# A change to a kernel

A Trainium2 kernel in raw Bass. Each change is traced through the code before it is run; then its result is given, and at the end why.

## The inputs

From the reference program:

~~~python
kernel_name = 'mk_recurrent_d1_jaxref_r8_1856e0'
~~~

The reference program's inputs, by name, type and shape:

~~~text
L0_attn_x: float32 [2, 1024, 512]
L0_attn_w_qkv: float32 [1536, 512]
L0_attn_b_qkv: float32 [1536]
L0_attn_w_out: float32 [512, 512]
L0_attn_b_out: float32 [512]
L0_ffn_w_gate: float32 [8, 170, 64]
L0_ffn_w_up: float32 [8, 170, 64]
L0_ffn_w_down: float32 [8, 64, 170]
~~~

## The kernel

This version passes the check below. Parts that the changes do not touch are left out, as marked.

~~~python
import concourse.bass as bass
from concourse import mybir
from contextlib import ExitStack
B, S, D, H = 2, 1024, 512, 32
HD = D // H
T = B * S
P = 128
KT = D // P
CH = 512
NCH = T // CH
TT = CH // P
OC = 8
HO, DO = 1366 // OC, D // OC
HID = OC * HO
HT = -(-HID // P)
GRP = HO // 2
EPS = 1e-5
TRIPLES = [(1, 2, 3), (1, 4, 5), (1, 7, 6), (2, 4, 6), (2, 5, 7), (3, 4, 7), (3, 6, 5)]
QH = 4
NQ = H // QH
QUADS = B * NQ
KB = S // P
ROWS_QK = 3 * HD
ROWS_MAX = ROWS_QK + 3
ROWS_ALL = ROWS_MAX + 2
HALF = P // 2
PAIRS = QH // 2
M_SCALE = 2.0 ** 15
SLOTS = 3
INV_SCALE = 4.0
X_SCALE = 2.0 ** 8
# ... lines 32 to 34 left out
A_SCALE = 2.0 ** -7
QK_SCALE = A_SCALE / X_SCALE
MASKED = -1.0e9 * INV_SCALE * (W_LARGEST * A_SCALE) ** 2
LOWEST = -3.0e38
# ... lines 39 to 42 left out
    by = [[None] * OC for _ in range(OC)]
    by[0][0] = (0, 1.0)
    for i in range(1, OC):
        by[i][i] = (0, 1.0)
        by[i][0] = (i, 1.0)
        by[0][i] = (i, -1.0)
# ... lines 49 to 54 left out
NQK = 2 * KT
TILES = NQK + TT
LN_STEPS = 4 + 4 + 1 + 4 + 4
NSIG = 3
# ... lines 59 to 62 left out
def max_tiles():
    out = []
    for half in range(2):
        for qb in range(4 * half, KB):
            keys = min(CH, P * (qb + 1) - CH * half)
# ... lines 68 to 73 left out
def masked_tile(qb, k0, keys):
    return k0 + keys == (qb + 1) * P
MRING = 3
# ... lines 77 to 79 left out
ROWS_AT = 5
# ... lines 81 to 88 left out
STEPS = steps()
NST = len(STEPS)
# ... lines 91 to 97 left out
PSLOTS = 5
CONSTS = 15
LATE = [t % SLOTS for t in (QUADS - 3, QUADS - 2)]
FCH = [2, 3, 0, 1]
FTILES = 2 * HT + TT
# ... lines 103 to 108 stand in the diff
        return at, at % MRING
    if u == QUADS:
        return QUADS * NITEM - 1, (QUADS * NITEM - 1) % MRING
    return u * NITEM - 1 + i, (i - 1) % MRING
def interleave(first, ahead, lead):
    main = []
    for n in range(NST):
        if n >= LAG:
            main.append(("products", 0, n - LAG, 4 * COLS[n - LAG]))
        elif not first:
            main.append(("products", -1, NST + n - LAG, 4 * COLS[NST + n - LAG]))
        main += [("scores", 0, (n, pair), COLS[n] + P * len(STEPS[n][1]) * (n in DIAG)) for pair in range(2)]
    items = [(1, i) for i in range(LEAD, NITEM)] if ahead else []
    items += [(2, i) for i in (range(LEAD) if lead else [ROWS_AT])] if ahead else []
    cost = [PARTS_COST if i == ROWS_AT else MAXT[i - (i > ROWS_AT)][3] * MAXT[i - (i > ROWS_AT)][5] + 64 for _, i in items]
    whole, done, out, spent = sum(m[3] for m in main) * (1 if lead else LAST_PACE), 0, [], 0
    for m in main:
        out.append(m[:3])
        done += m[3]
        while items and (spent + cost[0] / 2) * whole <= done * (sum(cost) + spent):
            spent += cost.pop(0)
            out.append(("maximum", *items.pop(0)))
    return out + [("maximum", *x) for x in items]
def work_order():
    early = [(0, i) for i in range(NITEM) if i != ROWS_AT] + [(1, i) for i in range(LEAD)]
    tiles = [(j, p) for j in range(NCH) for p in range(FTILES)]
    order, given = [], 0
    for n, tile in enumerate(tiles):
        order.append(("ffn", *tile))
        due = max(n + 1 - F_FIRST, 0) * len(early) // (len(tiles) - F_FIRST)
        order += [("maximum", *x) for x in early[given:due]]
        given = max(given, due)
    for t in range(QUADS):
        for kind, a, b in interleave(t == 0, t + 1 < QUADS, t + 2 < QUADS):
            if kind == "scores":
# ... lines 144 to 149 stand in the diff
    f32, bf16, f16, i32 = mybir.dt.float32, mybir.dt.bfloat16, mybir.dt.float16, mybir.dt.int32
    ALU, ACT, AX = mybir.AluOpType, mybir.ActivationFunctionType, mybir.AxisListType
    q_scr = nc.dram_tensor("q_scr", [B, 2, D, S], f16, kind="Internal").ap()
    k_scr = nc.dram_tensor("k_scr", [B, 2, D, S], f16, kind="Internal").ap()
    c_scr = nc.dram_tensor("c_scr", [ROWS_MAX - ROWS_QK, PAIRS, S], f16, kind="Internal").ap()
    x_scr = nc.dram_tensor("x_scr", [2, P, 2 * KT * CH], f16, kind="Internal").ap()
    v_scr = nc.dram_tensor("v_scr", [T, D], f32, kind="Internal").ap()
    g_scr = nc.dram_tensor("g_scr", [T, D], f32, kind="Internal").ap()
    o_scr = nc.dram_tensor("o_scr", [B, 2, NQ, P, CH], f32, kind="Internal").ap()
    r_scr = nc.dram_tensor("r_scr", [B, 2, NQ, QH, CH], f32, kind="Internal").ap()
    xf = x.rearrange("b s d -> (b s) d")
    outf = out.rearrange("b s d -> (b s) d")
    top = ExitStack()
    with top:
        def alloc(stack, name, shape, dt):
            return stack.enter_context(nc.sbuf_tensor(name, shape, dt))
        def sem(name):
            return top.enter_context(nc.semaphore(name))
        psum = top.enter_context(nc.psum_tensor("psum", [P, 8, CH], f32))
        banks = [psum[:, i, :] for i in range(8)]
# ... lines 170 to 172 left out
        causal = alloc(top, "causal", [P, 2, P], bf16)
        unit = alloc(top, "unit", [P, 2, P], bf16)
        ahead = alloc(top, "ahead", [P, CH], bf16)
# ... lines 176 to 179 left out
        out_scale = alloc(top, "out_scale", [P, 1], f32)
        gate_half = alloc(top, "gate_half", [P, 1], f32)
        down_half = alloc(top, "down_half", [P, 1], f32)
        OW = alloc(top, "OW", [P, 2, KT, D], f16)
# ... lines 184 to 186 left out
        Vs = [alloc(top, f"Vs{i}", [P, KB, 2 * QH * HD], f32) for i in range(SLOTS)]
        mx = [alloc(top, f"mx{i}", [P, 2, PAIRS, KB], f32) for i in range(2)]
        mx2 = [alloc(top, f"mx2{i}", [P, 2, PAIRS, KB // 2], f32) for i in range(2)]
        mshown = [alloc(top, f"mshown{i}", [P, CH], bf16) for i in range(2)]
        mparts = alloc(top, "mparts", [P, 3, 2, PAIRS * KB], f16)
        mrows = alloc(top, "mrows", [2 * QH * KB, P], f16)
        osum = [alloc(top, f"osum{i}", [P, CH], f32) for i in range(2)]
        N_MG, N_MD, N_HH = KT * 2 * HID // 2, HT * D // 2, HT * CH // 2
        room = alloc(top, "room", [P, N_MG + N_MD + (NSIG + 2) * CH + 2 * N_HH], f32)
        at = [0]
# ... lines 197 to 199 left out
        MG = take(N_MG).bitcast(f16).rearrange("p (t w h) -> p t w h", t=KT, w=2)
# ... lines 201 to 245 left out
        c_rows = alloc(one, "c_rows", [P, (ROWS_MAX - ROWS_QK) * PAIRS * S // P], f16)
        asum = alloc(one, "asum", [P, 3], f32)
        mean = alloc(one, "mean", [P, 3], f32)
        half = alloc(one, "half", [P, 3], f32)
# ... lines 250 to 255 left out
        probs = [alloc(two, f"probs{i}", [P, QH, CH], f32) for i in range(PSLOTS)]
        sums_room = [alloc(two, f"sums_room{i}", [P, KT, CH], f32) for i in range(2)]
        bo_row = alloc(two, "bo_row", [P, D], f32)
        den = alloc(two, "den", [P, NCH, P], f32)
        def chunk_view(x):
            return x.rearrange("p (k t) -> p k t", k=KT)
# ... lines 262 to 267 stand in the diff
        gate = [tail[3]] + late
        v_room = [Vs[i][:].rearrange("p k c -> p (k c)").rearrange("p (t d) -> p t d", d=D) for i in LATE]
        xhalf = [[x[:, t:t + 2, :] for t in (0, 2)] for x in (tail[4], probs[0], probs[1])]
        xhalf.insert(1, v_room)
        xres = [[x[t // 2][:, t % 2, :] for t in range(TT)] for x in xhalf]
# ... lines 273 to 296 left out
        mean_read = sem("mean_read")
# ... lines 298 to 319 left out
        g_stored = [sem(f"g_stored{i}") for i in range(2)]
        q_ones = sem("q_ones")
        v_ones = sem("v_ones")
        stacked = [sem(f"stacked{i}") for i in range(SLOTS)]
        max_filled = sem("max_filled")
        max_read = sem("max_read")
# ... lines 326 to 329 left out
        exp_done = sem("exp_done")
        pv_done = sem("pv_done")
        o_copied = sem("o_copied")
        o_stored = [sem(f"o_stored{i}") for i in range(2)]
        bo_loaded = sem("bo_loaded")
        den_loaded = sem("den_loaded")
        den_done = sem("den_done")
        rec_stored = sem("rec_stored")
        num_loaded = [sem(f"num_loaded{i}") for i in range(NCH)]
# ... lines 339 to 346 stand in the diff
        fin_done = sem("fin_done")
        last_done = sem("last_done")
        fin_stored = sem("fin_stored")
        NTT = 4
        ACT_DOWN = 6
# ... lines 352 to 356 left out
        m_bank = [banks[4], banks[5], banks[7]]
        pv_bank = banks[6]
        f_banks = [banks[i] for i in (6, 0, 2, 1, 3)]
# ... lines 360 to 369 left out
        SIDE_X = [0, 9, 19, 27]
        SIDE_SUM = {2: 4, 3: 13}
        SIDE_W = {n: (5 if n < 3 * KT else 14 - KT) + n - 2 * KT for n in range(2 * KT, NWT)}
        SIDE_MEAN, SIDE_TERN, SIDE_DOWN = 18, 23, 31
# ... lines 374 to 382 left out
        def _(sp):
# ... lines 384 to 419 left out
            def store(t, c):
                sp.wait_ge(o_copied, t * 2 + c + 1)
                sp.dma_start(o_scr[t // NQ, c, t % NQ], osum[c][:]).then_inc(o_stored[c], 16)
            def store_gated(j, t):
                n = j * TT + t
                sp.wait_ge(f_evac, j * FTILES + 2 * HT + t + 1)
                sp.dma_start(g_scr[FCH[j] * CH + t * P:FCH[j] * CH + (t + 1) * P, :], g_stage[n % 2]).then_inc(g_stored[n % 2], 16)
# ... lines 427 to 431 left out
            for t in range(TT):
                sp.dma_start(xin[:, t, :], xf[t * P:(t + 1) * P, :]).then_inc(x_tile_loaded[t], 16)
# ... lines 434 to 439 left out
            for w, src in enumerate((w_gate, w_up)):
                for g in range(2):
                    sp.dma_start(GN[:, w, g], src[:, g * GRP:(g + 1) * GRP, :].rearrange("j p d -> p j d")).then_inc(ffn_loaded, 16)
# ... lines 443 to 447 left out
            for c in range(NCH):
# ... lines 449 to 452 left out
                if c + 2 < NCH:
                    next_x(c + 2)
            sp.wait_ge(c_stored, 16)
            for i in range(2):
                sp.wait_ge(qk_stored[i], 16 + NCH * KT * 16)
                sp.wait_ge(v_stored[i], 16 + NCH * TT // 2 * 16)
            for i in range(SLOTS):
                for u in range(2):
# ... lines 461 to 469 stand in the diff
                        store(t - 1, 1)
                    if n == 6:
                        store(t, 0)
                if w[0] == "maximum" and w[2] == ROWS_AT and w[1] > 0:
                    maximum(w[1] - 1)
                if w[0] == "ffn":
                    if w[2] == 2 * HT - 1 and w[1] < 2:
                        x_again(w[1] + 2)
                    if w[2] > 2 * HT:
# ... lines 479 to 545 stand in the diff
                        sp.wait_ge(fin_done, c * TT + t + 1)
                    else:
                        sp.wait_ge(last_done, t + 1)
                    sp.dma_start(outf[c * CH + t * P:c * CH + (t + 1) * P, :], xres[c][t]).then_inc(fin_stored, 16)
            sp.wait_ge(fin_stored, NCH * TT * 16)
        @block.gpsimd
        def _(pool):
# ... lines 553 to 555 left out
            nc.gpsimd.memset(causal[:], 0.0).then_inc(s_const, 1)
            nc.gpsimd.memset(unit[:], 0.0).then_inc(s_const, 1)
            nc.gpsimd.memset(ones[:], 1.0).then_inc(s_const, 1)
            nc.gpsimd.memset(ahead[:], 0.0).then_inc(s_const, 1)
# ... lines 560 to 567 left out
            pool.dma_start(bv_row[:], b_qkv[2 * D:3 * D].partition_broadcast(P)).then_inc(bias_loaded, 16)
            for u in range(2):
                rows = slice(u * HALF, (u + 1) * HALF)
                pool.wait_ge(s_const, 10 + 2 * u)
                nc.gpsimd.affine_select(out=causal[rows], in_=causal[rows], compare_op=ALU.is_ge, fill=MASKED, base=0,
                                        pattern=[[HALF, 2], [-1, P]], channel_multiplier=1).then_inc(s_const, 1)
                pool.wait_ge(s_const, 11 + 2 * u)
                nc.gpsimd.affine_select(out=unit[rows], in_=unit[rows], compare_op=ALU.not_equal, fill=1.0, base=0,
                                        pattern=[[HALF, 2], [-1, P]], channel_multiplier=1).then_inc(s_const, 1)
            pool.wait_ge(s_const, 14)
            nc.gpsimd.affine_select(out=ahead[:], in_=ahead[:], compare_op=ALU.is_ge, fill=MASKED, base=CH - P,
                                    pattern=[[-1, CH]], channel_multiplier=1).then_inc(s_const, 1)
            primed = [(q3_done, 2), (exp_done, 2), (max_read, MRING), (pv_done, PSLOTS), (m_stacked, 32), (o_stored[0], 16), (o_stored[1], 16)]
            primed += [(x, 16) for x in qk_stored + v_stored]
            for n, (ring, count) in enumerate(primed):
# ... lines 583 to 589 stand in the diff
                    nc.gpsimd.tensor_tensor(qk_stage[m % 2][:, 1, :], rest[m % 2][:], qk_stage[m % 2][:, 0, :], ALU.subtract).then_inc(q3_done, 1)
            for j in range(NCH):
                for t in range(HT):
# ... lines 593 to 598 stand in the diff
                    nc.gpsimd.tensor_tensor(xres[c][t], gate[c][:, t, :], xres[c][t], ALU.add).then_inc(fin_done, 1)
        @block.scalar
        def _(act):
            def root_of(c):
                act.wait_ge(ln_step, c * LN_STEPS + 9)
                nc.scalar.activation(std[:], var_eps[:], ACT.Sqrt).then_inc(std_done, 1)
            def split_x(c, kt):
# ... lines 606 to 608 left out
                nc.scalar.activation(X16[c % 2][:, 0, kt, :], banks[(SIDE_X[c] + kt) % 2], ACT.Identity, scale=X_SCALE).then_inc(xh_done, 1)
            def high_weight(n):
# ... lines 611 to 613 left out
                src = wt_bank(n) if n < 2 * KT else banks[SIDE_W[n] % 2]
                nc.scalar.activation(hi, src, ACT.Identity, scale=wscale[:, og:og + 1]).then_inc(wh_done, 1)
            def squares(og):
                act.wait_ge(w_loaded[og], 16)
                nc.scalar.activation(dump[og], wslot[og].rearrange("p t d -> p (t d)"), ACT.Square, accum_out=wsum[:, 3 + og:4 + og]).then_inc(squared, 1)
            def copy_ternary(n):
                w, jq = divmod(n, 2)
                act.wait_ge(tt_done, n + 1)
                src = banks[(SIDE_TERN + n) % 2].bitcast(bf16)[:, 0:OC * (GRP + 1)].rearrange("p (j g o) -> p j g o", g=2, o=GRP + 1)
                nc.scalar.activation(TTs[:, w, jq * (OC // 2):(jq + 1) * (OC // 2), :].rearrange("p j (g o) -> p j g o", g=2),
                                     src[:, :, :, 0:GRP], ACT.Identity).then_inc(tt_copied, 1)
            def place_down(i):
                for k in range(OC):
                    j, sign = OCT[k][i]
                    rows = slice(DO * (k % 2), DO * (k % 2 + 1))
                    nc.scalar.mul(MDn[rows, k // 2, i, :], dtern[rows, j, :], sign).then_inc(mdn_act, 1)
            def copy_down(m):
                rows = hidden_rows(m)
                act.wait_ge(mdt_done, m + 1)
                nc.scalar.activation(MD[0:rows, m, :], banks[(SIDE_DOWN + m) % 2][0:rows].bitcast(bf16)[:, 0:D], ACT.Identity).then_inc(md_done, 1)
            def sizes():
                act.wait_ge(ffn_loaded, 6 * 16)
                act.wait_ge(asum_done, 1)
                for w in range(2):
                    nc.scalar.activation(gtern[:, w].rearrange("p g j d -> p (g j d)"), GN[:, w].rearrange("p g j d -> p (g j d)"), ACT.Abs,
                                         accum_out=asum[0:GRP, w:w + 1]).then_inc(asum_done, 1)
                nc.scalar.activation(dtern[0:DO].rearrange("p j d -> p (j d)"), DN[0:DO].rearrange("p j d -> p (j d)"), ACT.Abs,
                                     accum_out=asum[0:DO, 2:3]).then_inc(asum_done, 1)
# ... lines 642 to 691 left out
            def exponential(t, n, pair):
                act.wait_ge(s_filled, t * (2 * NST) + 2 * n + pair + 1)
                act.wait_ge(pv_done, t * NST + n + 1)
                nc.scalar.activation(probs[n % PSLOTS][:, 2 * pair:2 * pair + 2, 0:COLS[n]], s_bank[pair][:, :, 0:COLS[n]],
                                     ACT.Exp, scale=exp_scale[:, 0:1]).then_inc(exp_done, 1)
            def copy_out(t, c, n):
                act.wait_ge(pv_done, t * NST + n + 1 + PSLOTS)
                act.wait_ge(o_stored[c], t * 16 + 16)
                nc.scalar.activation(osum[c][:], pv_bank, ACT.Copy).then_inc(o_copied, 1)
            def tangent(j, p):
                tile = j * FTILES + p
                if p < 2 * HT:
                    t = p // 2
                    n, scale = hidden_rows(t), gate_half
                else:
                    t = HT + p - 2 * HT
                    n, scale = P, down_half
                act.wait_ge(f_filled, tile + 1)
                if j * FSIG + t >= NSIG:
                    if t < NSIG:
                        act.wait_ge(f_evac, j * FTILES - NSIG + t + 1)
                    elif t < HT + NSIG:
                        act.wait_ge(hl_done, j * HT + t - NSIG + 1)
                    else:
                        act.wait_ge(f_evac, tile - NSIG + 1)
                nc.scalar.activation(hid[t % NSIG][0:n], f_bank(tile)[0:n], ACT.Tanh, scale=scale[0:n, 0:1]).then_inc(f_sig, 1)
            def high(j, t):
# ... lines 719 to 731 stand in the diff
                    exponential(t, n, pair)
                    if pair == 1 and n == LAG - 2 and t > 0:
# ... lines 734 to 739 stand in the diff
                        high(j, HT - 1)
                    if p >= 2 * HT or p % 2 == 0:
# ... lines 742 to 751 stand in the diff
            meant = [0]
            def link(ins, signal, count):
                count[0] += 1
                ins.then_inc(signal, 1)
                dve.wait_ge(signal, count[0])
            def normalise_x(c, stage):
# ... lines 758 to 769 left out
                if stage == 2:
                    dve.wait_ge(ln_step, base + 8)
                    nc.vector.tensor_scalar(var_eps[:], moments[:, :, 1], EPS, None, ALU.add).then_inc(ln_step, 1)
                if stage == 3:
                    dve.wait_ge(std_done, c + 1)
                    nc.vector.reciprocal(rstd0[:], std[:]).then_inc(ln_step, 1)
                    dve.wait_ge(ln_step, base + 10)
                    nc.vector.tensor_tensor(newton[:, 0], var_eps[:], rstd0[:], ALU.mult).then_inc(ln_step, 1)
                    dve.wait_ge(ln_step, base + 11)
                    nc.vector.scalar_tensor_tensor(out=newton[:, 1], in0=newton[:, 0], scalar=-0.5, in1=rstd0[:],
                                                   op0=ALU.mult, op1=ALU.mult).then_inc(ln_step, 1)
                    dve.wait_ge(ln_step, base + 12)
                    nc.vector.scalar_tensor_tensor(out=rstd[:], in0=newton[:, 1], scalar=1.5, in1=rstd0[:],
                                                   op0=ALU.add, op1=ALU.mult).then_inc(ln_step, 1)
# ... lines 784 to 792 left out
            def low_weight(n):
                og, kt, hi, lo = weight(n)
                dve.wait_ge(wh_done, n + 1)
                src = wt_bank(n) if n < 2 * KT else banks[SIDE_W[n] % 2]
# ... lines 797 to 888 left out
            for c in range(NCH):
                for m in range(NQK):
# ... lines 891 to 909 left out
                    if c + 1 < NCH and m in LN_AT:
                        normalise_x(c + 1, LN_AT.index(m))
                for t in range(TT):
                    values(c, t)
                    if c + 1 < NCH:
# ... lines 915 to 917 left out
            def read_max(t, i):
                at, bank = position(t, i)
                s = t % 2
                dve.wait_ge(max_filled, at + 1)
                if i == ROWS_AT:
                    dve.wait_ge(m_stacked, t * 32)
                    nc.vector.tensor_copy(mrows[:], m_bank[bank][0:2 * QH * KB, 0:P // 2].bitcast(f16)).then_inc(max_read, 1)
# ... lines 925 to 936 stand in the diff
            def parts(t):
                s = t % 2
                dve.wait_ge(max_read, position(t, NITEM - 1)[0] + 1 + MRING)
                back = mx[s][:].rearrange("p u h q -> p (u h) q")[:, :, 4:8]
                nc.vector.tensor_tensor(back, back, mx2[s][:].rearrange("p u h q -> p (u h) q"), ALU.max).then_inc(max_step, 1)
                found = mx[s][:].rearrange("p u h q -> p u (h q)")
                high, low = (mparts[:, 0:2, r, :] for r in range(2))
                dve.wait_ge(max_step, t * MSTEP + 1)
                nc.vector.tensor_scalar(high, found, -1.0 / M_SCALE, None, ALU.mult).then_inc(max_step, 1)
                dve.wait_ge(max_step, t * MSTEP + 2)
                nc.vector.scalar_tensor_tensor(out=low, in0=found, scalar=-1.0 / M_SCALE, in1=high, op0=ALU.mult,
                                               op1=ALU.subtract).then_inc(max_step, 1)
            def gated(j, p):
# ... lines 950 to 953 left out
                if p < 2 * HT and p % 2:
                    dve.wait_ge(f_filled, tile + 1)
                    dve.wait_ge(f_evac, tile)
                    nc.vector.scalar_tensor_tensor(out=held, in0=f_bank(tile)[0:n], scalar=H_SCALE / 2, in1=held, op0=ALU.mult, op1=ALU.mult).then_inc(f_evac, 1)
                    return
                dve.wait_ge(f_sig, j * FSIG + t + 1)
                if t < HT:
                    nc.vector.scalar_tensor_tensor(out=held, in0=held, scalar=1.0, in1=f_bank(tile)[0:n], op0=ALU.add, op1=ALU.mult).then_inc(f_evac, 1)
                    return
                d = j * TT + t - HT
# ... lines 964 to 1022 stand in the diff
                if k >= 2:
                    pe.wait_ge(*SIDES[k - 2])
                return banks[k % 2]
            def transpose_x(c, kt):
                if kt == 0:
                    pe.wait_ge(ln_step, (c + 1) * LN_STEPS)
                bank = side(SIDE_X[c] + kt)
                for t in range(TT):
                    last = nc.tensor.transpose(bank[:, t * P:(t + 1) * P], xin[:, t, kt * P:(kt + 1) * P], identf[:])
                last.then_inc(xt_done, 1)
            def transpose_weight(n):
# ... lines 1034 to 1036 left out
                elif kt == 0:
                    pe.wait_ge(w_loaded[og], 16)
                if n >= 2 * KT:
                    bank = side(SIDE_W[n])
                else:
                    bank = wt_bank(n)
                    if n > KT:
                        pe.wait_ge(wl_done, n - KT)
                for t in range(TT):
                    last = nc.tensor.transpose(bank[:, t * P:(t + 1) * P], wslot[og][:, t, kt * P:(kt + 1) * P], identf[:])
                last.then_inc(wt_done, 1)
            def sum_squares(og):
# ... lines 1049 to 1051 left out
                bank = banks[7] if og < 2 else side(SIDE_SUM[og])
                columns = [(0, 1, 2, 3, 7), (4, 8), (5, 9), (6,)][og]
                for i in columns:
                    last = nc.tensor.matmul(bank[:, og:og + 1], ones[:], wsum[:, i:i + 1], start=(i == columns[0]), stop=(i == columns[-1]))
                last.then_inc(sum_done, 1)
# ... lines 1057 to 1063 left out
            def query_key(c, m):
                cols = slice(m * P, (m + 1) * P)
                bank = ring_bank(c * TILES + m)
# ... lines 1067 to 1117 left out
            for c in range(NCH):
# ... lines 1119 to 1133 left out
                for t in range(TT):
# ... lines 1135 to 1140 left out
                    elif t < TT - 1:
                        transpose_x(c + 1, t + 1)
            def fill_max(t, i):
                at, bank = position(t, i)
                s = t % SLOTS
                if i == 0:
                    if t == 0:
                        pe.wait_ge(q_ones, SLOTS * 2 * 16)
                        pe.wait_ge(evac_done, NCH * TILES)
                    pe.wait_ge(stacked[s], stack_uses(t))
                pe.wait_ge(max_read, at + 1)
                if i == ROWS_AT:
                    if t == 1:
                        pe.wait_ge(parts_filled, 1)
                    pe.wait_ge(max_step, t * MSTEP)
                    nc.tensor.transpose(m_bank[bank][0:3 * QH * KB, 0:P // 2].bitcast(f16), mparts[:].rearrange("p u r n -> p (u r n)"), ident16[:]
# ... lines 1157 to 1172 stand in the diff
                s = t % SLOTS
                if n == 0 and pair == 0:
                    if t == 0:
                        pe.wait_ge(f_evac, NCH * FTILES)
                    pe.wait_ge(m_stacked, t * 32 + 64)
                pe.wait_ge(exp_done, t * (2 * NST) + 2 * n + pair + 1)
                for kb, at, cols in blocks:
                    for u in range(2):
                        rows = slice(u * HALF, u * HALF + ROWS_ALL)
                        last = nc.tensor.matmul(s_bank[pair][:, u, at:at + cols], Ks[s][rows, pair, kb * P:(kb + 1) * P],
                                                Qs[s][rows, pair, (c + 1) * CH - cols:(c + 1) * CH], start=(at == 0), stop=n not in DIAG)
                if n in DIAG:
                    apart = max(blocks[-1][1] // P, 1)
                    for r in range(2):
                        for u in range(2):
                            half = slice(u * HALF, (u + 1) * HALF)
                            squares = s_bank[pair][:, u, :].rearrange("p (a q) -> p a q", q=P)[:, 0:(len(blocks) - 1) * apart + 1:apart, r * HALF:(r + 1) * HALF]
                            last = nc.tensor.matmul(squares, causal[half, r], unit[half, 0, 0:HALF].unsqueeze(1).to_broadcast([HALF, len(blocks), HALF]),
                                                    start=False, stop=(r == 1))
                last.then_inc(s_filled, 1)
            def products(t, n):
                c, blocks = STEPS[n]
                s = t % SLOTS
                if t == 0 and n == 0:
                    pe.wait_ge(v_ones, SLOTS)
                pe.wait_ge(exp_done, t * (2 * NST) + 2 * n + 2 + 2)
                if blocks[0][0] == 0 and not (t == 0 and c == 0):
                    pe.wait_ge(o_copied, t * 2 + c)
                for kb, at, cols in blocks:
                    for h in range(QH):
                        last = nc.tensor.matmul(pv_bank[32 * h:32 * h + 32, CH - cols:CH], Vs[s][:, kb, h::QH],
                                                probs[n % PSLOTS][:, h, at:at + cols], start=(kb == 0), stop=(kb == 4 * c + 3))
                last.then_inc(pv_done, 1)
            def ffn(j, p):
                tile = j * FTILES + p
                bank = f_bank(tile)
                if tile >= FRING:
                    pe.wait_ge(f_evac, tile - FRING + 1)
                elif tile in (0, 2, 4):
                    pe.wait_ge(evac_done, NCH * TILES - (4, 0, 2, 0, 1)[tile])
                else:
                    pe.wait_ge(md_done, HT - 1 + (tile == 3))
                if p < 2 * HT:
                    t, w = divmod(p, 2)
                    n = hidden_rows(t)
                    if p == 0 and j >= 2:
                        pe.wait_ge(x_back[j % 2], 16)
                    if j == 0:
                        pe.wait_ge(mg_done, (t * P + n - 1) // HO + 1)
                    for kt in range(KT):
                        wt = MG[:, kt, w, t * P:t * P + n]
                        nc.tensor.matmul(bank[0:n], wt, X16[j % 2][:, 0, kt, :], start=(kt == 0), stop=False)
                        last = nc.tensor.matmul(bank[0:n], wt, X16[j % 2][:, 1, kt, :], start=False, stop=(kt == KT - 1))
                else:
                    t = p - 2 * HT
                    tok = slice(t * P, (t + 1) * P)
                    if j == 0 and t == 0:
                        pe.wait_ge(md_done, HT)
                    for k in range(HT):
                        n = hidden_rows(k)
                        if t == 0:
                            pe.wait_ge(hl_done, j * HT + k + 1)
# ... lines 1235 to 1240 stand in the diff
                elif w[0] == "products":
# ... lines 1242 to 1264 stand in the diff
    slopes = np.float32(1.0) / np.power(np.float32(2.0), m)
    rest = slopes[:, None] * np.arange(1 - S, 1, dtype=np.float32)[None, :] * np.float32(INV_SCALE)
    parts = []
    for _ in range(3):
        parts.append(rest.astype(np.float16))
# ... lines 1270 to 1273 left out
def kernel(**inputs):
# ... lines 1275 to 1279 left out
    args = [nc.dram_tensor(n, a.shape, mybir.dt.from_np(a.dtype), kind="ExternalInput").ap() for n, a in arrays.items()]
# ... lines 1281 to 1286 left out
~~~

## The check

Each version is built for the chip and then run in the instruction-level simulator with its race detector on. The run must end, and the outputs must be finite and agree with the reference within bounds. A version can fail by a data race, a semaphore race, a deadlock, NaN or inf, wrong values, a read of memory that it has not written, or a refusal by the build. The simulator fills memory that was never written with NaN and refuses most reads of bytes that still belong to an earlier tile.

## Change 1, to the kernel above

~~~diff
--- before.py
+++ after.py
@@ -103,6 +103,8 @@
 FSIG = HT + TT
 FRING = 5
 F_FIRST = 2 * FTILES
+SUMS_AT, INVERT_AT, RECIPROCALS_AT, HIGH_AT = NQ + 1, NQ + 2, NQ + 3, NQ + 5
+PROJ_BANKS = [4, 5, 7, 4, 5, 7, 0, 1, 2, 3, 6, 4, 5, 7, 0, 1]
 def position(u, i):
     if u == 0:
         at = i - (i > ROWS_AT)
@@ -144,6 +146,8 @@
                 order.append((kind, t, *b))
             else:
                 order.append((kind, t + a, b))
+            if kind == "scores" and t == QUADS - 1 and b[1] == 1 and 1 <= b[0] <= 2 * TT:
+                order.append(("project", *divmod(b[0] - 1, 2)))
     return order + [("products", QUADS - 1, n) for n in range(NST - LAG, NST)]
 ORDER = work_order()
 def program(nc, x, w_qkv, b_qkv, w_out, b_out, w_gate, w_up, w_down, alibi, out):
@@ -262,6 +266,7 @@
         AA = [[chunk_view(room[:, (2 * i + r) * N_TILE:(2 * i + r + 1) * N_TILE].bitcast(f16)) for i in range(2)] for r, N_TILE in ((0, KT * CH // 2), (1, KT * CH // 2))]
         AH, AL = AA
         tail = [chunk_view(room[:, (2 + i) * KT * CH:(3 + i) * KT * CH]) for i in range(5)]
+        shown = [room[:, 7 * KT * CH + i * CH:7 * KT * CH + (i + 1) * CH] for i in range(2)]
         late = [chunk_view(QKs[i][:].rearrange("p a h t -> p (a h t)").bitcast(f32)) for i in LATE + [(QUADS - 1) % SLOTS]]
         num = [sums_room[0][:], sums_room[1][:], tail[0], probs[2][:]]
         rec = [tail[1], tail[2]]
@@ -339,8 +344,10 @@
         rec_loaded = [sem(f"rec_loaded{i}") for i in range(2)]
         tok_loaded = [sem(f"tok_loaded{i}") for i in range(NCH)]
         att_done = sem("att_done")
+        att_late = sem("att_late")
         ah_done = sem("ah_done")
         al_done = sem("al_done")
+        al_late = sem("al_late")
         proj_done = sem("proj_done")
         proj_read = sem("proj_read")
         gated_done = sem("gated_done")
@@ -461,9 +468,51 @@
                     sp.dma_start(Qs[i][u * HALF + ROWS_QK:u * HALF + ROWS_MAX], c_scr).then_inc(q_ones, 16)
             for i in range(SLOTS):
                 load(i)
+            def denominators(c):
+                src = o_scr[c // 2, c % 2].rearrange("q (h x d) t -> x d (q h) t", x=2, d=HD)[1, 0]
+                sp.dma_start(den[:, c, :], src.rearrange("n (a t) -> n a t", t=P)).then_inc(den_loaded, 16)
+            def inverted(c):
+                sp.wait_ge(den_done, c + 1)
+                sp.dma_start(r_scr[c // 2, c % 2].rearrange("q h (a t) -> (q h) a t", t=P), den[:, c, :]).then_inc(rec_stored, 16)
+            def reciprocals(c):
+                sp.wait_ge(rec_stored, c * 16 + 16)
+                if c >= 2:
+                    sp.wait_ge(att_done, 2 * KT)
+                for kt in range(KT):
+                    src = r_scr[c // 2, c % 2, 2 * kt:2 * kt + 2].rearrange("u h t -> (u h) t").unsqueeze(1)
+                    sp.dma_start(rec[c % 2][:, kt], src.to_broadcast([2 * QH, HD, CH])).then_inc(rec_loaded[c % 2], 16)
+            def sums(c):
+                for kt in range(KT):
+                    src = o_scr[c // 2, c % 2, 2 * kt:2 * kt + 2].rearrange("u (h x d) t -> x (u h) d t", x=2, d=HD)
+                    sp.dma_start(num[c][:, kt], src[0]).then_inc(num_loaded[c], 16)
+            def gates(c):
+                sp.dma_start(gate[c], g_scr[c * CH:(c + 1) * CH, :].rearrange("(t p) d -> p t d", p=P)).then_inc(tok_loaded[c], 16)
+            def residuals(c):
+                for t in range(0, TT, 2):
+                    src = xf[c * CH + t * P:c * CH + (t + 2) * P, :].rearrange("(t p) d -> p t d", p=P)
+                    sp.dma_start(xhalf[c][t // 2], src).then_inc(tok_loaded[c], 16)
             def beside(w):
                 if w[0] == "scores" and w[3] == 1:
                     t, n = w[1], w[2]
+                    if t == 0 and n == 0:
+                        store_gated(NCH - 1, TT - 1)
+                    if t == SUMS_AT and n == 0:
+                        sp.dma_start(bo_row[:], b_out.partition_broadcast(P)).then_inc(bo_loaded, 16)
+                        for c in range(2):
+                            sp.wait_ge(o_stored[c], NQ * 16 + 16)
+                            denominators(c)
+                        for c in range(2):
+                            sums(c)
+                    if t == INVERT_AT and n == 0:
+                        for c in range(2):
+                            sp.wait_ge(g_stored[c], NCH * TT // 2 * 16)
+                        gates(0)
+                        residuals(0)
+                    if t == RECIPROCALS_AT and n == 0:
+                        for c in range(2):
+                            inverted(c)
+                        for c in range(2):
+                            reciprocals(c)
                     if n == 0 and SLOTS - 2 <= t <= QUADS - 3:
                         load(t + 2)
                     if n == 3 and t > 0:
@@ -479,67 +528,31 @@
                         store_gated(w[1], w[2] - 2 * HT - 1)
                     if w[2] == 0 and w[1] > 0:
                         store_gated(w[1] - 1, TT - 1)
-            def denominators(c):
-                src = o_scr[c // 2, c % 2].rearrange("q (h x d) t -> x d (q h) t", x=2, d=HD)[1, 0]
-                sp.dma_start(den[:, c, :], src.rearrange("n (a t) -> n a t", t=P)).then_inc(den_loaded, 16)
-            def inverted(c):
-                sp.wait_ge(den_done, c + 1)
-                sp.dma_start(r_scr[c // 2, c % 2].rearrange("q h (a t) -> (q h) a t", t=P), den[:, c, :]).then_inc(rec_stored, 16)
-            def reciprocals(c):
-                sp.wait_ge(rec_stored, c * 16 + 16)
-                if c >= 2:
-                    sp.wait_ge(att_done, (c - 1) * KT)
-                for kt in range(KT):
-                    src = r_scr[c // 2, c % 2, 2 * kt:2 * kt + 2].rearrange("u h t -> (u h) t").unsqueeze(1)
-                    sp.dma_start(rec[c % 2][:, kt], src.to_broadcast([2 * QH, HD, CH])).then_inc(rec_loaded[c % 2], 16)
-            def sums(c):
-                for kt in range(KT):
-                    src = o_scr[c // 2, c % 2, 2 * kt:2 * kt + 2].rearrange("u (h x d) t -> x (u h) d t", x=2, d=HD)
-                    sp.dma_start(num[c][:, kt], src[0]).then_inc(num_loaded[c], 16)
-            def gates(c):
-                sp.dma_start(gate[c], g_scr[c * CH:(c + 1) * CH, :].rearrange("(t p) d -> p t d", p=P)).then_inc(tok_loaded[c], 16)
-            def residuals(c):
-                for t in range(0, TT, 2):
-                    src = xf[c * CH + t * P:c * CH + (t + 2) * P, :].rearrange("(t p) d -> p t d", p=P)
-                    sp.dma_start(xhalf[c][t // 2], src).then_inc(tok_loaded[c], 16)
             last_quad = ORDER.index(("scores", QUADS - 1, 0, 0))
             for w in ORDER[:last_quad]:
                 beside(w)
-            sp.dma_start(bo_row[:], b_out.partition_broadcast(P)).then_inc(bo_loaded, 16)
-            for c in range(2):
-                sp.wait_ge(o_stored[c], NQ * 16 + 16)
-                denominators(c)
-            for c in range(2):
-                sums(c)
-            store_gated(NCH - 1, TT - 1)
-            for c in range(2):
-                sp.wait_ge(g_stored[c], NCH * TT // 2 * 16)
-            residuals(0)
-            inverted(0)
-            reciprocals(0)
+            store(QUADS - 2, 1)
             sp.wait_ge(s_filled, (QUADS - 1) * (2 * NST))
-            gates(0)
             gates(1)
-            store(QUADS - 2, 1)
-            inverted(1)
-            reciprocals(1)
-            store(QUADS - 1, 0)
+            gates(2)
             sp.wait_ge(pv_done, (QUADS - 1) * NST + PSLOTS)
             residuals(1)
+            store(QUADS - 1, 0)
             sp.wait_ge(o_stored[0], QUADS * 16 + 16)
             denominators(2)
             sums(2)
+            inverted(2)
+            reciprocals(2)
+            sp.wait_ge(pv_done, (QUADS - 1) * NST + PSLOTS + 6)
+            residuals(2)
             store(QUADS - 1, 1)
-            inverted(2)
             sp.wait_ge(o_stored[1], QUADS * 16 + 16)
             denominators(3)
-            reciprocals(2)
             sums(3)
             inverted(3)
             reciprocals(3)
-            for c in range(2, NCH):
-                gates(c)
-                residuals(c)
+            gates(3)
+            residuals(3)
             for c in range(NCH):
                 for t in range(TT):
                     if c < NCH - 1:
@@ -583,7 +596,7 @@
                 nc.gpsimd.memset(primer[:, n:n + 1], 0.0).then_inc(ring, count)
             nc.gpsimd.memset(mparts[:, 2], 0.0).then_inc(parts_filled, 1)
             for i in range(SLOTS):
-                nc.gpsimd.memset(Vs[i][:, :, QH * HD:], 1.0).then_inc(v_ones, 1)
+                nc.gpsimd.memset(Vs[i][:, :, QH * HD:], 1.0 / QK_SCALE).then_inc(v_ones, 1)
             for c in range(NCH):
                 for m in range(NQK):
                     pool.wait_ge(evac_done, c * TILES + m + 1)
@@ -593,6 +606,15 @@
                     n = hidden_rows(t)
                     pool.wait_ge(hh_done, j * HT + t + 1)
                     nc.gpsimd.tensor_tensor(HLs[0:n, t, :], hid[t % NSIG][0:n], HHs[0:n, t, :], ALU.subtract).then_inc(hl_done, 1)
+            for c in range(2):
+                pool.wait_ge(num_loaded[c], KT * 16)
+                pool.wait_ge(rec_loaded[c], KT * 16)
+                for kt in range(KT):
+                    nc.gpsimd.tensor_tensor(num[c][:, kt, :], num[c][:, kt, :], rec[c][:, kt, :], ALU.mult).then_inc(att_done, 1)
+            for c in range(2):
+                for kt in range(KT):
+                    pool.wait_ge(ah_done, c * KT + kt + 1)
+                    nc.gpsimd.tensor_tensor(AL[c][:, kt, :], num[c][:, kt, :], AH[c][:, kt, :], ALU.subtract).then_inc(al_done, 1)
             for c in range(NCH - 1):
                 for t in range(TT):
                     pool.wait_ge(gated_done, c * TT + t + 1)
@@ -719,13 +741,13 @@
                 n = hidden_rows(t)
                 act.wait_ge(f_evac, j * FTILES + 2 * t + 2)
                 nc.scalar.activation(HHs[0:n, t, :], hid[t % NSIG][0:n], ACT.Identity).then_inc(hh_done, 1)
-            def high_attention(c):
+            def high_attention(c, kt):
                 if c >= 2:
                     act.wait_ge(proj_done, (c - 1) * TT)
-                for kt in range(KT):
+                    act.wait_ge(att_late, (c - 2) * KT + kt + 1)
+                else:
                     act.wait_ge(att_done, c * KT + kt + 1)
-                    nc.scalar.activation(AH[c % 2][:, kt, :], num[c][:, kt, :], ACT.Identity, scale=QK_SCALE).then_inc(ah_done, 1)
-            act.wait_ge(mean_read, 2)
+                nc.scalar.activation(AH[c % 2][:, kt, :], num[c][:, kt, :], ACT.Identity).then_inc(ah_done, 1)
             for w in ORDER:
                 if w[0] == "scores":
                     t, n, pair = w[1:]
@@ -734,6 +756,8 @@
                         copy_out(t - 1, 1, ENDS[1])
                     if pair == 1 and n == ENDS[0] + LAG - 1:
                         copy_out(t, 0, ENDS[0])
+                    if pair == 1 and t == HIGH_AT and n < 2 * KT:
+                        high_attention(*divmod(n, KT))
                 if w[0] == "ffn":
                     j, p = w[1:]
                     if p == 2 * HT:
@@ -742,10 +766,10 @@
                         tangent(j, p)
                     if p < 2 * HT and p % 2 == 0 and p:
                         high(j, p // 2 - 1)
-            high_attention(0)
             copy_out(QUADS - 1, 1, ENDS[1])
-            for c in range(1, NCH):
-                high_attention(c)
+            for c in range(2, NCH):
+                for kt in range(KT):
+                    high_attention(c, kt)
         @block.vector
         def _(dve):
             scaled = [0]
@@ -925,12 +949,14 @@
                     return
                 qb, u, pair, n, k0, keys = max_tile(i)
                 dst = mx[s][:, u, pair:pair + n, qb:qb + 1] if k0 == 0 else mx2[s][:, u, pair:pair + n, qb - 4:qb - 3]
-                if n == 1 and masked_tile(qb, k0, keys):
+                if masked_tile(qb, k0, keys):
                     dve.wait_ge(s_const, CONSTS)
                     dve.wait_ge(max_read, at - 1 + MRING)
-                    nc.vector.tensor_tensor_reduce(out=mshown[at % 2][:, 0:keys], in0=m_bank[bank][:, 0:keys], in1=ahead[:, CH - keys:], scale=1.0,
-                                                   scalar=LOWEST, op0=ALU.add, op1=ALU.max, accum_out=dst.rearrange("p h q -> p (h q)")
-                                                   ).then_inc(max_read, 1)
+                    for hh in range(n):
+                        cols = slice(hh * keys, (hh + 1) * keys)
+                        last = nc.vector.tensor_tensor_reduce(out=mshown[at % 2][:, cols], in0=m_bank[bank][:, cols], in1=ahead[:, CH - keys:], scale=1.0,
+                                                              scalar=LOWEST, op0=ALU.add, op1=ALU.max, accum_out=dst[:, hh, :])
+                    last.then_inc(max_read, 1)
                     return
                 nc.vector.tensor_reduce(dst, m_bank[bank][:, 0:n * keys].rearrange("p (n k) -> p n k", n=n), AX.X, ALU.max
                                         ).then_inc(max_read, 1)
@@ -964,59 +990,61 @@
                 if d >= 2:
                     dve.wait_ge(g_stored[d % 2], d // 2 * 16)
                 nc.vector.scalar_tensor_tensor(out=g_stage[d % 2], in0=held, scalar=1.0, in1=f_bank(tile), op0=ALU.add, op1=ALU.mult).then_inc(f_evac, 1)
+            def invert(c):
+                dve.wait_ge(den_loaded, max(c + 1, 2) * 16)
+                nc.vector.reciprocal(den[:, c, :], den[:, c, :]).then_inc(den_done, 1)
             for w in ORDER:
+                if w == ("scores", INVERT_AT, 0, 0):
+                    invert(0)
+                    invert(1)
                 if w[0] == "maximum":
                     read_max(w[1], w[2])
                     if w[2] == NITEM - 1:
                         parts(w[1])
                 if w[0] == "ffn":
                     gated(w[1], w[2])
-            def invert(c):
-                dve.wait_ge(den_loaded, max(c + 1, 2) * 16)
-                nc.vector.reciprocal(den[:, c, :], den[:, c, :]).then_inc(den_done, 1)
             def normalise(c):
                 dve.wait_ge(num_loaded[c], KT * 16)
-                dve.wait_ge(rec_loaded[c % 2], (c // 2 + 1) * KT * 16)
+                dve.wait_ge(rec_loaded[c % 2], 2 * KT * 16)
                 for kt in range(KT):
-                    nc.vector.tensor_tensor(num[c][:, kt, :], num[c][:, kt, :], rec[c % 2][:, kt, :], ALU.mult).then_inc(att_done, 1)
+                    nc.vector.tensor_tensor(num[c][:, kt, :], num[c][:, kt, :], rec[c % 2][:, kt, :], ALU.mult).then_inc(att_late, 1)
             def low(c):
-                if c >= 2:
-                    dve.wait_ge(proj_done, (c - 1) * TT)
                 for kt in range(KT):
                     dve.wait_ge(ah_done, c * KT + kt + 1)
-                    nc.vector.scalar_tensor_tensor(out=AL[c % 2][:, kt, :], in0=num[c][:, kt, :], scalar=QK_SCALE, in1=AH[c % 2][:, kt, :],
-                                                   op0=ALU.mult, op1=ALU.subtract).then_inc(al_done, 1)
-            def finish(c):
-                dve.wait_ge(tok_loaded[c], (1 + TT // 2) * 16)
+                    nc.vector.tensor_tensor(AL[c % 2][:, kt, :], num[c][:, kt, :], AH[c % 2][:, kt, :], ALU.subtract).then_inc(al_late, 1)
+            def finish(c, t):
+                n = c * TT + t
+                if t == 0:
+                    dve.wait_ge(tok_loaded[c], (1 + TT // 2) * 16)
+                dve.wait_ge(proj_done, n + 1)
+                if n >= 2:
+                    dve.wait_ge(gated_done, n - 1)
+                nc.vector.scalar_tensor_tensor(out=shown[t % 2], in0=banks[PROJ_BANKS[n]], scalar=out_scale[:, 0:1], in1=bo_row[:],
+                                               op0=ALU.mult, op1=ALU.add).then_inc(proj_read, 1)
+                dve.wait_ge(proj_read, n + 1)
+                nc.vector.scalar_tensor_tensor(out=gate[c][:, t, :], in0=gate[c][:, t, :], scalar=down_half[:, 0:1], in1=shown[t % 2],
+                                               op0=ALU.mult, op1=ALU.mult).then_inc(gated_done, 1)
+                if c == NCH - 1:
+                    dve.wait_ge(gated_done, n + 1)
+                    nc.vector.tensor_tensor(xres[c][t], gate[c][:, t, :], xres[c][t], ALU.add).then_inc(last_done, 1)
+            dve.wait_ge(bo_loaded, 16)
+            finish(0, 0)
+            finish(0, 1)
+            finish(0, 2)
+            invert(2)
+            finish(0, 3)
+            normalise(2)
+            finish(1, 0)
+            low(2)
+            finish(1, 1)
+            invert(3)
+            finish(1, 2)
+            finish(1, 3)
+            normalise(3)
+            low(3)
+            for c in range(2, NCH):
                 for t in range(TT):
-                    n = c * TT + t
-                    dve.wait_ge(proj_done, n + 1)
-                    if n >= 2:
-                        dve.wait_ge(gated_done, n - 1)
-                    nc.vector.scalar_tensor_tensor(out=osum[t % 2][:], in0=banks[TT * (c % 2) + t], scalar=out_scale[:, 0:1], in1=bo_row[:],
-                                                   op0=ALU.mult, op1=ALU.add).then_inc(proj_read, 1)
-                    dve.wait_ge(proj_read, n + 1)
-                    nc.vector.scalar_tensor_tensor(out=gate[c][:, t, :], in0=gate[c][:, t, :], scalar=down_half[:, 0:1], in1=osum[t % 2][:],
-                                                   op0=ALU.mult, op1=ALU.mult).then_inc(gated_done, 1)
-                    if c == NCH - 1:
-                        dve.wait_ge(gated_done, n + 1)
-                        nc.vector.tensor_tensor(xres[c][t], gate[c][:, t, :], xres[c][t], ALU.add).then_inc(last_done, 1)
-            invert(0)
-            invert(1)
-            dve.wait_ge(bo_loaded, 16)
-            normalise(0)
-            low(0)
-            normalise(1)
-            invert(2)
-            low(1)
-            invert(3)
-            for c in range(2):
-                dve.wait_ge(o_stored[c], QUADS * 16 + 16)
-            for c in range(NCH):
-                finish(c)
-                if c + 2 < NCH:
-                    normalise(c + 2)
-                    low(c + 2)
+                    finish(c, t)
         @block.tensor
         def _(pe):
             def side(k):
@@ -1157,16 +1185,11 @@
                                         ).then_inc(max_filled, 1)
                     return
                 qb, u, pair, n, k0, keys = max_tile(i)
-                masked = masked_tile(qb, k0, keys) and n > 1
-                rows, half = slice(u * HALF, u * HALF + ROWS_MAX), slice(u * HALF, (u + 1) * HALF)
+                rows = slice(u * HALF, u * HALF + ROWS_MAX)
                 tile = m_bank[bank][:, 0:n * keys].rearrange("p (n k) -> p n k", n=n)
                 for hh in range(n):
                     last = nc.tensor.matmul(tile[:, hh, :], Qs[s][rows, pair + hh, qb * P:(qb + 1) * P], Ks[s][rows, pair + hh, k0:k0 + keys],
-                                            start=(hh == 0), stop=not masked and hh == n - 1)
-                if masked:
-                    for r in range(2):
-                        last = nc.tensor.matmul(tile[:, :, keys - P:], unit[half, r], causal[half, r].unsqueeze(1).to_broadcast([HALF, n, P]),
-                                                start=False, stop=(r == 1))
+                                            start=(hh == 0), stop=(hh == n - 1))
                 last.then_inc(max_filled, 1)
             def scores(t, n, pair):
                 c, blocks = STEPS[n]
@@ -1235,6 +1258,30 @@
                         nc.tensor.matmul(bank, HHs[0:n, k, tok], MD[0:n, k, :], start=(k == 0), stop=False)
                         last = nc.tensor.matmul(bank, HLs[0:n, k, tok], MD[0:n, k, :], start=False, stop=(k == HT - 1))
                 last.then_inc(f_filled, 1)
+            def project(n, half):
+                c, t = divmod(n, TT)
+                tok, bank = slice(t * P, (t + 1) * P), banks[PROJ_BANKS[n]]
+                high, low = AH[c % 2], AL[c % 2]
+                if half == 0:
+                    if t == 0 and c < 2:
+                        pe.wait_ge(al_done, c * KT + KT)
+                    elif t == 0:
+                        pe.wait_ge(al_late, (c - 2) * KT + KT)
+                    if PROJ_BANKS[n] in PROJ_BANKS[:n]:
+                        before = max(i for i in range(n) if PROJ_BANKS[i] == PROJ_BANKS[n])
+                        pe.wait_ge(proj_read, before + 1)
+                    elif PROJ_BANKS[n] in (4, 5, 7):
+                        pe.wait_ge(max_read, position(QUADS, ROWS_AT)[0] + 1 + MRING)
+                    elif PROJ_BANKS[n] == 6:
+                        pe.wait_ge(o_copied, 2 * QUADS)
+                    else:
+                        pe.wait_ge(exp_done, QUADS * 2 * NST + 2)
+                for kt in range(half * KT // 2, (half + 1) * KT // 2):
+                    nc.tensor.matmul(bank, high[:, kt, tok], OW[:, 0, kt, :], start=(kt == 0), stop=False)
+                    nc.tensor.matmul(bank, high[:, kt, tok], OW[:, 1, kt, :], start=False, stop=False)
+                    last = nc.tensor.matmul(bank, low[:, kt, tok], OW[:, 0, kt, :], start=False, stop=(kt == KT - 1))
+                if half:
+                    last.then_inc(proj_done, 1)
             for w in ORDER:
                 if w[0] == "scores":
                     scores(*w[1:])
@@ -1242,23 +1289,13 @@
                     products(*w[1:])
                 elif w[0] == "maximum":
                     fill_max(*w[1:])
+                elif w[0] == "ffn":
+                    ffn(*w[1:])
                 else:
-                    ffn(*w[1:])
-            for c in range(NCH):
-                if c == 1:
-                    pe.wait_ge(o_copied, 2 * QUADS)
-                    pe.wait_ge(max_read, position(QUADS, ROWS_AT)[0] + 1 + MRING)
-                pe.wait_ge(al_done, c * KT + KT)
-                high, low = AH[c % 2], AL[c % 2]
-                for t in range(TT):
-                    tok, bank = slice(t * P, (t + 1) * P), banks[TT * (c % 2) + t]
-                    if c >= 2:
-                        pe.wait_ge(proj_read, (c - 2) * TT + t + 1)
-                    for kt in range(KT):
-                        nc.tensor.matmul(bank, high[:, kt, tok], OW[:, 0, kt, :], start=(kt == 0), stop=False)
-                        nc.tensor.matmul(bank, high[:, kt, tok], OW[:, 1, kt, :], start=False, stop=False)
-                        last = nc.tensor.matmul(bank, low[:, kt, tok], OW[:, 0, kt, :], start=False, stop=(kt == KT - 1))
-                    last.then_inc(proj_done, 1)
+                    project(*w[1:])
+            for n in range(TT, NCH * TT):
+                project(n, 0)
+                project(n, 1)
 def alibi_parts():
     import numpy as np
     m = np.arange(1, H + 1, dtype=np.float32) * np.float32(8 / H)
~~~

### Trace

1. Hunks in order.
- Constants: `SUMS_AT=9`, `INVERT_AT=10`, `RECIPROCALS_AT=11`, `HIGH_AT=13` (NQ=8, QUADS=16); `PROJ_BANKS`.
- `work_order` adds `("project", n, half)` in quad 15.
- `shown`: two [P,512] fp32 views in `room`.
- New semaphores `att_late`, `al_late`.
- SP: `denominators`, `inverted`, `reciprocals`, `sums`, `gates`, `residuals` move ahead of `beside`; chunks 0 and 1 run at t=9, 10, 11; the tail is reordered.
- Pool: `Vs` ones become `1.0 / QK_SCALE`; Pool multiplies `num` and makes `AL` for chunks 0 and 1.
- ACT: `high_attention(c, kt)` without scale, partly at t=13; `act.wait_ge(mean_read, 2)` goes.
- DVE: masked maxima loop over `hh`; `invert(0)`, `invert(1)` at t=10; new finish order; `osum` becomes `shown`.
- PE: mask matmuls leave `fill_max`; `project` replaces the final loop.

2. Does `shown` fit, and is it free? HID=1360, HT=11. `room` holds 5440 + 2816 + 2560 + 5632 = 16448 floats. `shown` covers 14336 to 15360; `tail[4]` ends at 14336. In range, with no overlap with the tails. Its first write waits on `proj_done`, which follows the whole FFN.

3. Do the scales agree? `QK_SCALE` is 2^-7/2^8 = 2^-15, so the ones rows hold 2^15 and the denominators grow by 2^15. The reciprocal then carries 2^-15, and `num*rec` equals the old `QK_SCALE*num*rec`. Dropping `scale=QK_SCALE` in AH and in AL matches; powers of two lose nothing.

4. Is the masked maximum still right with n>1? `ahead` keeps column j where 512-128+p-j >= 0. Sliced from 512-keys, key k is kept when k <= keys-128+p, which is the causal limit for a tile ending at (qb+1)*128. Each `hh` reads its own `cols`, and n*keys fits the bank because the unmasked path reads the same width. Only the second instruction increments `max_read`. The first precedes it on VectorE, whose queue the Trainium skill's PSUM page calls strict FIFO; the two write disjoint columns of `mshown` and `dst`. Nothing wrong shows.

5. SP at t=0: `store_gated(3, 3)` waits `f_evac` 3*26+22+4 = 104, which is every FFN tile, and DVE reaches it before any score needs it. Closed.

6. SP at t=9, n=0: `sp.wait_ge(o_stored[c], NQ*16+16)` asks for 144, that is the priming 16 plus stores 0..7. `store(8, 0)` has been issued by then. Could its increments stand in for store 7's? `copy_out(8, 0)` waited `o_stored[0] >= 8*16+16`, and `store(8, 0)` waits on that copy, so stores 0..7 had already landed. `store(7, 1)` is the last for c=1. Sound.

7. `denominators(0)` and `denominators(1)` both go out on `den_loaded`. `invert(0)` waits `max(c+1,2)*16` = 32 and so does `invert(1)`; only the full total satisfies either. DVE meets the inverts at ("scores",10,0,0), after SP's t=9 issue; no cycle.

8. SP at t=10: `g_stored` waits 128 = 8 stores of 16 each. `gates(0)` writes `tail[3]` and `residuals(0)` `tail[4]`, both after the FFN and its stores. Fine.

9. SP at t=11:
`for c in range(2): inverted(c)` and then `for c in range(2): reciprocals(c)`.
`inverted(0)` waits `den_done >= 1` and issues a DMA to `r_scr[0,0]` with `.then_inc(rec_stored, 16)`. `inverted(1)` waits `den_done >= 2` and issues a DMA to `r_scr[0,1]`, also `+16` on `rec_stored`. Nothing between them waits on `rec_stored`. Then `reciprocals(0)` does `sp.wait_ge(rec_stored, 16)`.
Can the second store's increments meet that 16? Both are in flight. The DMA page states that two DMAs through one queue are not ordered in completion, and that two DMAs in flight on one semaphore let "sem >= 16·(k+1)" pass before DMA k has landed. So 16 may be reached by store 1 alone, or by a mix of both. `reciprocals(0)` would then read `r_scr[0,0]` before store 0 has landed there.

10. Does some other line order store 0 before that wait? `den_done >= 2` comes from DVE and says nothing of the store. Both inverts finished back to back at t=10, so the two DMAs go out together. In the old text the pairs were `inverted(0); reciprocals(0)` and later `inverted(1); reciprocals(1)`, each wait with one store outstanding. The grouping by loops breaks that, and `c*16+16` was not raised for c=0. `reciprocals(1)` waits 32, the full total, but it comes after. The suspicion stands: a wait that different increments can meet.

11. Later SP tail: `inverted(2); reciprocals(2)` waits 48 with one store outstanding; `inverted(3); reciprocals(3)` comes after, waiting 64. Sound. `rec[0]` is rewritten once `att_done >= 8`, all of Pool's reads. `gates(1)` and `gates(2)` write slots 1 and 2 of `QKs` after every score of quad 14. `residuals(1)` waits `pv_done` 15*NST+5, priming included, so all products of quad 14 are done.

12. PE banks: project 0..2 use 4, 5, 7 after the last `max_read` (the transpose for u=16 is ordered in quad 14). Project 3 reuses bank 4 after `proj_read >= 1`, which `finish(0, 0)` gives once `tok_loaded[0]` and `bo_loaded` are met; neither needs quad 15. Banks 0..3 wait the last `exp_done` and bank 6 the last `o_copied`. No cycle appears. `finish(0, 3)` sits behind `invert(2)`, but PE inside quad 15 needs only `proj_read` 1.

13. `mean_read` on ACT: its increments are in left-out lines, so whether another wait orders `gate_half` for `tangent` is not visible; no finding rests on it.

14. Weighing: the values, PSUM banks and waits checked hold. The fault at t=11 is in printed lines and on every run both stores share `rec_stored` while 16 is awaited. A data race on `r_scr` is its consequence, but the semaphore itself is what a detector would name. The forecast is a semaphore race at `reciprocals(0)`.

Verdict before the run: it fails with a semaphore race (chance of passing: 8 in 100).

### Result

The version failed with a semaphore race.

~~~text
SemaphoreRace: SP (I-542) waits for semaphore $181 rec_stored >= 16, which can be met by SP (I-538) (incremented it to 16) and also by SP (I-540) (incremented it to 32): on hardware the wait may pass after either.
~~~

## Trying a fix

Steps 9 and 10 found this fault: I-538 and I-540 are the stores of `inverted(0)` and `inverted(1)`, and I-542 is the wait of `reciprocals(0)` for 16. One repair is to count both stores. Raising that wait to 32, as `invert` does for `den_loaded`, keeps the grouping.

~~~diff
--- before.py
+++ after.py
@@ -476,5 +476,5 @@
                 sp.dma_start(r_scr[c // 2, c % 2].rearrange("q h (a t) -> (q h) a t", t=P), den[:, c, :]).then_inc(rec_stored, 16)
             def reciprocals(c):
-                sp.wait_ge(rec_stored, c * 16 + 16)
+                sp.wait_ge(rec_stored, max(c + 1, 2) * 16)
                 if c >= 2:
                     sp.wait_ge(att_done, 2 * KT)
~~~

Chunks 0 and 1 now wait for 32, the full total of the two stores in flight, both issued before the wait, so no deadlock arises. Chunks 2 and 3 still wait for 48 and 64 with one store outstanding. The matching `den_loaded`, `rec_loaded` and `o_stored` waits hold on the printed lines. What remains is a fault this one hid, for instance behind the removed `mean_read` wait, whose increments are left out. A pass is likely. Chance of passing: 87 in 100.

The patched version passed the check.

The run confirms that a wait for both stores removes the semaphore race, and the check found no fault hidden behind it; the patched version was not run on a chip. The patch cures the fault. It gives up one overlap: the broadcasts into `rec[0]` now wait for the store of chunk 1 as well. No other printed wait needs the same mending. The pass does not prove each hunk by itself, and the remark on `mean_read` rests on left-out lines.

## Why change 1 failed

The DMA page of the Trainium skill gives the rule: when two DMAs in flight share one semaphore, a partial count does not say which has landed. Before the change, `reciprocals(0)` came before `inverted(1)`, so one store was outstanding at each wait.

A chip could be harmed too (not run): each engine posts its own increment, so the broadcast into `rec[0]` may read part of `r_scr[0,0]` before the reciprocals land.

The trace in hindsight. The forecast of the trace was right. Step 9 decided it, and step 10 rightly ruled out `den_done` as an order for the store.

Recounted and correct: 104 for `store_gated(3, 3)`, 144 and 128 in steps 6 and 8, 16448 floats in step 2, 48 and 64 in step 11.

Step 13 touches left-out lines and rests no finding on them. The patched version keeps every other hunk and passes, so the check accepts the masked maximum, the scales, the `project` banks and the removed `mean_read` wait together, though it tested none of them alone.

To carry over. When a change issues several DMAs that share one semaphore ahead of a wait on it, check that the wait counts all of them, or that each increment it does not count is ordered after the wait or after the increments it counts. A semaphore of its own for each DMA in flight also serves.
